# Split-precision channel mix: x and the block-diagonal weights as float32r high and low parts, prepared on the Scalar and GpSimd engines

A Trainium2 kernel in raw Bass, reviewed for correctness before it was run.

## The reference

~~~python
import numpy as np
import jax
import jax.numpy as jnp
def _softmax(x, axis=-1):
    return jax.nn.softmax(x, axis=axis)
def _gelu(x):
    return jax.nn.gelu(x, approximate=True)
def _silu(x):
    return jax.nn.silu(x)
def _sigmoid(x):
    return jax.nn.sigmoid(x)
def _layernorm(x, axis=-1, eps=1e-05):
    m = jnp.mean(x, axis=axis, keepdims=True)
    v = jnp.var(x, axis=axis, keepdims=True)
    return (x - m) / jnp.sqrt(v + eps)
def _scatter_add(tgt, idx, src, axis=0):
    return tgt.at[idx].add(src)
def _segment_sum(src, seg, n):
    return jax.ops.segment_sum(src, seg, n)
kernel_name = 'mk_adaln_ffn_d1_seqx_r8_947eaa'
def setup_inputs(seed: int=0):
    np.random.seed(seed)
    _w = jnp.asarray
    def _rec_inputs():
        import jax
        import jax.numpy as jnp
        _rk = jax.random.key(seed)
        x = -0.000125 + 0.9999 * jax.random.normal(jax.random.fold_in(_rk, 1), (128, 32, 512), jnp.float32)
        _lenS = 32 - jax.random.randint(jax.random.fold_in(_rk, 7), (128,), 0, max(1, 32 // 4) + 1, jnp.int32)
        _lenS2 = 32 - jax.random.randint(jax.random.fold_in(_rk, 8), (128,), 0, max(1, 32 // 4) + 1, jnp.int32)
        cond_128 = 0.0061147 + 1.02565 * jax.random.normal(jax.random.fold_in(_rk, 11), (128, 128), jnp.float32)
        return (x, cond_128)
    x, cond_128 = _rec_inputs()
    def _L0_cond_setup():
        import jax, jax.numpy as jnp
        import numpy as np
        K = 8
        T = 1.0
        D_EMBD = 128
        IN_C = 32
        OUT_C = 32
        BS = 32
        H = 512
        HID = 128
        key = jax.random.key(seed)
        ks = jax.random.split(key, 10)
        s = lambda fan_in: 1.0 / np.sqrt(fan_in)
        return {'x': jax.random.normal(ks[0], (BS, IN_C, H), dtype=jnp.float32), 'embedding': jax.random.normal(ks[1], (BS, D_EMBD), dtype=jnp.float32), 'W0': jax.random.normal(ks[2], (D_EMBD, HID), dtype=jnp.float32) * s(D_EMBD), 'b0': jnp.zeros((HID,), dtype=jnp.float32), 'W1': jax.random.normal(ks[3], (HID, HID), dtype=jnp.float32) * s(HID), 'b1': jnp.zeros((HID,), dtype=jnp.float32), 'W2': jax.random.normal(ks[4], (HID, K), dtype=jnp.float32) * s(HID), 'b2': jnp.zeros((K,), dtype=jnp.float32), 'weight': jax.random.normal(ks[5], (K, OUT_C, IN_C, 1), dtype=jnp.float32) * s(IN_C), 'bias_k': jax.random.normal(ks[6], (K, OUT_C), dtype=jnp.float32) * 0.1}
    _L0_cond_all = _L0_cond_setup()
    _L0_cond_in = {k: v for k, v in _L0_cond_all.items() if k in ('W0', 'b0', 'W1', 'b1', 'W2', 'b2', 'weight', 'bias_k')}
    del _L0_cond_all
    def _L0_ffn_setup():
        import jax, jax.numpy as jnp
        import numpy as np
        B, S, D, O, R, E = (4, 256, 512, 512, 16, 8)
        SCALING = 32.0 / 16.0
        key = jax.random.key(seed)
        ks = jax.random.split(key, 7)
        x = jax.random.normal(ks[0], (B, S, D), dtype=jnp.float32)
        W_base = jax.random.normal(ks[1], (O, D), dtype=jnp.float32) * 0.02
        b_base = jnp.zeros((O,), dtype=jnp.float32)
        A_w = jax.random.normal(ks[2], (R, D), dtype=jnp.float32) * 0.02
        B_w = jax.random.normal(ks[3], (O, R), dtype=jnp.float32) * 0.02
        router_w = jax.random.normal(ks[4], (E, D), dtype=jnp.float32) * 0.02
        cores = jax.random.normal(ks[5], (E, R, R), dtype=jnp.float32)
        return {'x': x, 'W_base': W_base, 'b_base': b_base, 'A_w': A_w, 'B_w': B_w, 'router_w': router_w, 'cores': cores}
    _L0_ffn_all = _L0_ffn_setup()
    _L0_ffn_in = {k: v for k, v in _L0_ffn_all.items() if k in ('W_base', 'b_base', 'A_w', 'B_w', 'router_w', 'cores')}
    del _L0_ffn_all
    return {'x': x, 'cond_128': cond_128, 'L0_cond_W0': _L0_cond_in['W0'], 'L0_cond_b0': _L0_cond_in['b0'], 'L0_cond_W1': _L0_cond_in['W1'], 'L0_cond_b1': _L0_cond_in['b1'], 'L0_cond_W2': _L0_cond_in['W2'], 'L0_cond_b2': _L0_cond_in['b2'], 'L0_cond_weight': _L0_cond_in['weight'], 'L0_cond_bias_k': _L0_cond_in['bias_k'], 'L0_ffn_W_base': _L0_ffn_in['W_base'], 'L0_ffn_b_base': _L0_ffn_in['b_base'], 'L0_ffn_A_w': _L0_ffn_in['A_w'], 'L0_ffn_B_w': _L0_ffn_in['B_w'], 'L0_ffn_router_w': _L0_ffn_in['router_w'], 'L0_ffn_cores': _L0_ffn_in['cores']}
def reference(x, cond_128, L0_cond_W0, L0_cond_b0, L0_cond_W1, L0_cond_b1, L0_cond_W2, L0_cond_b2, L0_cond_weight, L0_cond_bias_k, L0_ffn_W_base, L0_ffn_b_base, L0_ffn_A_w, L0_ffn_B_w, L0_ffn_router_w, L0_ffn_cores):
    import jax
    import jax.numpy as jnp
    def _L0_cond_ref(x, embedding, W0, b0, W1, b1, W2, b2, weight, bias_k):
        import jax, jax.numpy as jnp
        import numpy as np
        K = 8
        T = 1.0
        D_EMBD = 128
        IN_C = 32
        OUT_C = 32
        BS = 32
        H = 512
        HID = 128
        h = jax.nn.gelu(embedding @ W0 + b0, approximate=False)
        h = jax.nn.gelu(h @ W1 + b1, approximate=False)
        att = jax.nn.softmax((h @ W2 + b2) / T, axis=-1)
        agg_w = jnp.einsum('bk,koi->boi', att, weight[..., 0])
        agg_b = att @ bias_k
        out = jnp.einsum('boi,bih->boh', agg_w, x) + agg_b[:, :, None]
        return out
    def _L0_ffn_ref(x, W_base, b_base, A_w, B_w, router_w, cores):
        import jax, jax.numpy as jnp
        import numpy as np
        B, S, D, O, R, E = (4, 256, 512, 512, 16, 8)
        SCALING = 32.0 / 16.0
        result = jnp.einsum('bsd,od->bso', x, W_base) + b_base
        ax = jnp.einsum('bsd,rd->bsr', x, A_w)
        probs = jax.nn.softmax(jnp.einsum('bsd,ed->bse', x, router_w), axis=-1)
        per_expert = jnp.einsum('bsr,erq->bseq', ax, cores)
        mixed = jnp.einsum('bseq,bse->bsq', per_expert, probs)
        result = result + jnp.einsum('bsr,or->bso', mixed, B_w) * SCALING
        return result
    x = x + _L0_ffn_ref(_L0_cond_ref(x, cond_128, L0_cond_W0, L0_cond_b0, L0_cond_W1, L0_cond_b1, L0_cond_W2, L0_cond_b2, L0_cond_weight, L0_cond_bias_k), L0_ffn_W_base, L0_ffn_b_base, L0_ffn_A_w, L0_ffn_B_w, L0_ffn_router_w, L0_ffn_cores)
    return x
_drawn_inputs = setup_inputs
def setup_inputs(seed=0):
    import zlib
    import numpy as np
    out = dict(_drawn_inputs(seed))
    spreads = {'L0_cond_b0': (0.0, 0.8),
     'L0_cond_b1': (0.0, 0.683),
     'L0_cond_b2': (0.0, 0.648),
     'L0_ffn_b_base': (0.0, 0.1)}
    factors = {'L0_cond_bias_k': 3.347, 'L0_ffn_router_w': 8.0}
    for name, (base, spread) in spreads.items():
        noise = np.random.default_rng([zlib.crc32(name.encode()), seed]).standard_normal(out[name].shape)
        drawn = base * np.exp(spread * noise) if base else spread * noise
        out[name] = jnp.asarray(drawn.astype(out[name].dtype))
    for name, factor in factors.items():
        out[name] = (out[name] * factor).astype(out[name].dtype)
    return out
~~~

## The kernel before

This version passed the check below.

~~~python
from contextlib import ExitStack
import concourse.bass as bass
from concourse import mybir
F32 = mybir.dt.float32
F32R = mybir.dt.float32r
ALU = mybir.AluOpType
ACT = mybir.ActivationFunctionType
AX_X = mybir.AxisListType.X
P = 128
GROUP = 8
WARM = (9, 3, 2, 9, 4, 4, 0, 4)
def adaln_ffn(nc, x, cond, W0, b0, W1, b1, W2, b2, weight, bias_k, W_base, b_base, A_w, B_w,
              router_w, cores, out):
    BATCH, CH, D = x.shape
    KC = W2.shape[1]
    O = W_base.shape[0]
    E, R, _ = cores.shape
    SPT = P // CH
    TILES = BATCH * CH // P
    GROUPS = TILES // GROUP
    DC = D // P
    OH = O // 2
    SM = R + E
    COLS = (OH + SM, OH)
    SCALING = 2.0
    KW, KB = KC * CH * CH // P, KC * CH // P
    AC = 8
    STACK = 3 * KC
    assert E * R == P and O % 2 == 0 and D % P == 0 and TILES % GROUP == 0 and BATCH == P
    HIGH, MIDDLE, LOW, BIAS = 0, 32, 64, 96
    YBUFS = 4
    NBIAS = 5
    x_t = x.rearrange("(g j s) c d -> g j (s c) d", j=GROUP, s=SPT)
    out_t = out.rearrange("(g j s) c d -> g j (s c) d", j=GROUP, s=SPT)
    with ExitStack() as ctx:
        def sb(name, shape, dt=F32):
            return ctx.enter_context(nc.sbuf_tensor(name, shape, dt))
        def ps(name, shape):
            return ctx.enter_context(nc.psum_tensor(name, shape, F32))
        def sem(name):
            return ctx.enter_context(nc.semaphore(name))
        ident = sb("ident", [P, P])
        ones_r = sb("ones_r", [P, P], F32R)
        gelu_one = sb("gelu_one", [P, 1])
        cond_sb = sb("cond_sb", [P, P])
        condT = sb("condT", [P, P])
        W0_sb = sb("W0_sb", [P, P])
        W1_sb = sb("W1_sb", [P, P])
        W2_sb = sb("W2_sb", [P, KC])
        b0_col = sb("b0_col", [P, 1])
        b1_col = sb("b1_col", [P, 1])
        b2_bc = sb("b2_bc", [P, KC])
        h1T = sb("h1T", [P, P])
        h2T = sb("h2T", [P, P])
        clog = sb("clog", [P, KC])
        cnmax = sb("cnmax", [P, 1])
        cexp = sb("cexp", [P, KC])
        csum = sb("csum", [P, 1])
        crinv = sb("crinv", [P, 1])
        att = sb("att", [P, KC])
        att_h = sb("att_h", [P, KC], F32R)
        att3 = sb("att3", [P, 3, KC])
        attS = sb("attS", [STACK, P], F32R)
        kw = sb("kw", [P, KW])
        kw_h = sb("kw_h", [P, KW], F32R)
        kw_l = sb("kw_l", [P, KW], F32R)
        kb = sb("kb", [P, KB])
        kb_h = sb("kb_h", [P, KB], F32R)
        kb_l = sb("kb_l", [P, KB], F32R)
        kwS = sb("kwS", [STACK, CH + 1, CH], F32R)
        ablk = sb("ablk", [P, TILES, SPT, CH])
        aggb_hl = sb("aggb_hl", [P, 2, CH], F32R)
        aggb_col = sb("aggb_col", [P, TILES])
        bias_rows = sb("bias_rows", [P, TILES * P])
        Wb_sb = sb("Wb_sb", [P, O // P, D])
        ar_sb = sb("ar_sb", [SM, D])
        Bw_sb = sb("Bw_sb", [P, O // P, R])
        bb_row = sb("bb_row", [1, O])
        cores_sb = sb("cores_sb", [P, R])
        WT_h = sb("WT_h", [P, DC, 2, COLS[0]], F32R)
        WT_l = sb("WT_l", [P, DC, 2, COLS[0]], F32R)
        wsum_s = sb("wsum_s", [P, SM])
        wsum_parts = sb("wsum_parts", [P, O // P, DC])
        scrap = sb("scrap", [P, O // P, P])
        scrap_ar = sb("scrap_ar", [SM, D])
        wsum_col = sb("wsum_col", [P, O // P])
        wsum_a = sb("wsum_a", [SM, 1])
        wsum_hl = sb("wsum_hl", [O // P, 2, P], F32R)
        bb_hl = sb("bb_hl", [1, 2, O], F32R)
        core_h = sb("core_h", [P, BIAS], F32R)
        core_l = sb("core_l", [P, BIAS], F32R)
        tail_w = sb("tail_w", [P, O], F32R)
        x_sb = sb("x_sb", [P, GROUP, D])
        yT_h = sb("yT_h", [P, YBUFS, DC, P], F32R)
        yT_l = sb("yT_l", [P, YBUFS, DC, P], F32R)
        small = sb("small", [P, SM])
        nmax = sb("nmax", [P, 1])
        eprob = sb("eprob", [P, E])
        esum = sb("esum", [P, 1])
        rinv = sb("rinv", [P, 1])
        z = sb("z", [P, E, R])
        zT_h = sb("zT_h", [P, P], F32R)
        zT_l = sb("zT_l", [P, P], F32R)
        tail_s = sb("tail_s", [P, 2, P], F32R)
        out_sb = sb("out_sb", [P, GROUP, O])
        pm = [ps("pm0", [P, 2, 512]), ps("pm1", [P, 2, 512])]
        pq = ps("pq", [P, 2, 512])
        px = ps("px", [P, 512])
        pz = ps("pz", [P, 512])
        agg_banks = [pq[:], pm[1][:], pm[0][:], pq[:]]
        w_banks = [pm[0][:, 0], pm[0][:, 1], pm[1][:, 0], pm[1][:, 1]]
        arT = pz[:, P:P + DC * SM]
        bwT = pm[1][0:R, 1]
        wsumT = pm[1][0:O // P, 0, 0:P]
        wsum_bc = pz[:, 0:SM]
        def pm_of(g, j):
            return pq if last_tile(g, j) else pm[j % 2]
        def pzT(g, j):
            return (px if last_tile(g, j) else pz)[:, 0:P]
        def pmT(g, j):
            return (px if last_tile(g, j) else pz)[0:BIAS, P:2 * P]
        def yT_bank(g, j):
            return pq[:, 1] if is_tile(g, j, 1) else px[:]
        ld_cond, ld_w0, ld_w1, ld_w2 = sem("ld_cond"), sem("ld_w0"), sem("ld_w1"), sem("ld_w2")
        ld_b0, ld_b1, ld_b2, ld_kw, ld_kb = sem("ld_b0"), sem("ld_b1"), sem("ld_b2"), sem("ld_kw"), sem("ld_kb")
        ld_ar, ld_bw, ld_bb = sem("ld_ar"), sem("ld_bw"), sem("ld_bb")
        ld_wb = [sem(f"ld_wb{k}") for k in range(DC)]
        ld_cores = sem("ld_cores")
        ld_x = [sem(f"ld_x{j}") for j in range(GROUP)]
        stored = [sem(f"stored{j}") for j in range(GROUP)]
        rows_back = sem("rows_back")
        tail_rows = sem("tail_rows")
        ones_set, zeros_set, ablk_zero_d, ablk_zero_p = (
            sem("ones_set"), sem("zeros_set"), sem("ablk_zero_d"), sem("ablk_zero_p"))
        ident_ok, tail_s_set = sem("ident_ok"), sem("tail_s_set")
        condT_ps, condT_ok = sem("condT_ps"), sem("condT_ok")
        h1_ps, h1_ok, h2_ps, h2_ok = sem("h1_ps"), sem("h1_ok"), sem("h2_ps"), sem("h2_ok")
        clog_ps, clog_ok, cnmax_ok, cexp_ok = sem("clog_ps"), sem("clog_ok"), sem("cnmax_ok"), sem("cexp_ok")
        crinv_ok, att_ok, att3_ok, attT_ps, attS_ok = (
            sem("crinv_ok"), sem("att_ok"), sem("att3_ok"), sem("attT_ps"), sem("attS_ok"))
        kw_h_ok, kw_l_ok, kwS_back = sem("kw_h_ok"), sem("kw_l_ok"), sem("kwS_back")
        kb_h_ok, kb_l_ok, kbS_back = sem("kb_h_ok"), sem("kb_l_ok"), sem("kbS_back")
        aggw_ps, ablk_a, ablk_d = sem("aggw_ps"), sem("ablk_a"), sem("ablk_d")
        aggb_ps, aggb_hl_ok, aggb_col_ok = sem("aggb_ps"), sem("aggb_hl_ok"), sem("aggb_col_ok")
        arT_ps, arT_h_ok, arT_l_ok = sem("arT_ps"), sem("arT_h_ok"), sem("arT_l_ok")
        wT_ps, wT_h_ok, wT_l_ok = sem("wT_ps"), sem("wT_h_ok"), sem("wT_l_ok")
        wsum_parts_ok, wsum_last_ok, wsum_a_ok, wsum_col_ok, wsum_ps = (
            sem("wsum_parts_ok"), sem("wsum_last_ok"), sem("wsum_a_ok"), sem("wsum_col_ok"), sem("wsum_ps"))
        wsum_h_ok, wsum_l_ok, wsum_s_ok = sem("wsum_h_ok"), sem("wsum_l_ok"), sem("wsum_s_ok")
        bb_h_ok, bb_l_ok = sem("bb_h_ok"), sem("bb_l_ok")
        bwT_ps, bwT_h_ok, bwT_l_ok = sem("bwT_ps"), sem("bwT_h_ok"), sem("bwT_l_ok")
        core_h_ok, core_l_ok = sem("core_h_ok"), sem("core_l_ok")
        yT_ps, yT_h_ok = sem("yT_ps"), sem("yT_h_ok")
        yT_l_ok, y0_l_ok = sem("yT_l_ok"), sem("y0_l_ok")
        u_ps = sem("u_ps")
        small_ok, nmax_ok, eprob_ok, rinv_ok, z_ok = (
            sem("small_ok"), sem("nmax_ok"), sem("eprob_ok"), sem("rinv_ok"), sem("z_ok"))
        zT_ps, zT_h_ok, zT_l_ok = sem("zT_ps"), sem("zT_h_ok"), sem("zT_l_ok")
        mT_ps, mT_h_ok, mT_l_ok = sem("mT_ps"), sem("mT_h_ok"), sem("mT_l_ok")
        brow_ok = sem("brow_ok")
        tail_ps = [sem("tail_ps0"), sem("tail_ps1")]
        final_ok = [sem("final_ok0"), sem("final_ok1")]
        block = ctx.enter_context(nc.Block())
        def tile_of(g, j):
            return g * GROUP + j
        def nth_of_parity(g, j):
            return g * (GROUP // 2) + j // 2
        def wait_past(eng, semaphore, n):
            if not (isinstance(n, int) and n <= 0):
                eng.wait_ge(semaphore, n)
        def back(g, j, n):
            return (g, j - n) if j >= n else (g - 1, j - n + GROUP)
        def ahead(g, j, n):
            return (g, j + n) if j + n < GROUP else (g + 1, j + n - GROUP)
        def real(g, j):
            return not isinstance(g, int) or 0 <= tile_of(g, j) < TILES
        def is_tile(g, j, t):
            return isinstance(g, int) and tile_of(g, j) == t
        def first(g, j):
            return is_tile(g, j, 0)
        def last_tile(g, j):
            return is_tile(g, j, TILES - 1)
        def run(eng, step, closing=None):
            for j in range(GROUP):
                step(0, j)
            with eng.Fori(1, GROUPS - 1) as g:
                for j in range(GROUP):
                    step(g, j)
            for j in range(GROUP - 2 if closing else GROUP):
                step(GROUPS - 1, j)
            if closing:
                closing(*((GROUPS - 1, GROUP - n) for n in (3, 2, 1)))
        @block.sync
        def _(sp):
            def load_wb(k):
                sp.dma_start(Wb_sb[:, :, k * P:(k + 1) * P],
                             W_base[:, k * P:(k + 1) * P].rearrange("(c p) d -> p c d", p=P)).then_inc(ld_wb[k], 16)
            def stack_kw(n, part):
                sp.dma_start(kwS[n * KC:(n + 1) * KC, 0:CH, :].bitcast(F32), part[:].bitcast(F32)).then_inc(kwS_back, 16)
            def stack_kb(n, part):
                sp.dma_start(kwS[n * KC:(n + 1) * KC, CH, :].bitcast(F32), part[:].bitcast(F32)).then_inc(kbS_back, 16)
            def load_x(g, j):
                sp.dma_start(x_sb[:, j, :], x_t[g, j]).then_inc(ld_x[j], 16)
            sp.dma_start(cond_sb[:], cond).then_inc(ld_cond, 16)
            sp.dma_start(W0_sb[:], W0).then_inc(ld_w0, 16)
            sp.dma_start(kw[:], weight.rearrange("k (h o) i one -> (k h) (o i one)", h=P // KC)).then_inc(ld_kw, 16)
            sp.dma_start(W1_sb[:], W1).then_inc(ld_w1, 16)
            load_wb(0)
            sp.wait_ge(kw_h_ok, 1)
            stack_kw(0, kw_h)
            stack_kw(1, kw_h)
            sp.wait_ge(kw_l_ok, 1)
            stack_kw(2, kw_l)
            load_wb(1)
            load_wb(2)
            load_wb(3)
            load_x(0, 0)
            load_x(0, 1)
            sp.wait_ge(kb_h_ok, 1)
            stack_kb(0, kb_h)
            stack_kb(1, kb_h)
            sp.wait_ge(kb_l_ok, 1)
            stack_kb(2, kb_l)
            load_x(0, 2)
            load_x(0, 3)
            sp.wait_ge(aggb_hl_ok, 2)
            for r, part in enumerate((0, 1, 0)):
                sp.dma_start(bias_rows[BIAS + r:BIAS + r + 1, :],
                             aggb_hl[:, part, :].bitcast(F32)).then_inc(rows_back, 16)
            sp.wait_ge(zeros_set, 1)
            sp.wait_ge(bb_l_ok, 1)
            sp.dma_start(tail_w[BIAS + 3:BIAS + NBIAS, :].bitcast(F32),
                         bb_hl[:].rearrange("p r o -> p (r o)").bitcast(F32)).then_inc(tail_rows, 16)
            load_x(0, 4)
            sp.wait_ge(wsum_h_ok, 1)
            sp.wait_ge(wsum_l_ok, 1)
            for r, part in enumerate((0, 0, 1)):
                sp.dma_start(tail_w[BIAS + r:BIAS + r + 1, :].bitcast(F32),
                             wsum_hl[:, part, :].bitcast(F32)).then_inc(tail_rows, 16)
            for j in range(5, GROUP):
                load_x(0, j)
            def store(g, j):
                n = nth_of_parity(g, j)
                if last_tile(g, j):
                    for h in range(2):
                        cols = slice(h * OH, (h + 1) * OH)
                        sp.wait_ge(final_ok[j % 2], n + h + 1)
                        sp.dma_start(out_t[g, j][:, cols], out_sb[:, j, cols]).then_inc(stored[j], 16)
                else:
                    sp.wait_ge(final_ok[j % 2], n + 1)
                    sp.dma_start(out_t[g, j], out_sb[:, j, :]).then_inc(stored[j], 16)
            def step(g, j):
                if real(g, j):
                    store(g, j)
                    if real(g + 1, j):
                        sp.wait_ge(yT_ps, tile_of(g, j) + 1)
                        load_x(g + 1, j)
            run(sp, step)
            for j in range(GROUP):
                sp.wait_ge(stored[j], 16 * (GROUPS + (1 if j == GROUP - 1 else 0)))
        @block.gpsimd
        def _(pool):
            pool.memset(ident[:], 0.0).then_inc(ident_ok, 1)
            pool.wait_ge(ident_ok, 1)
            pool.affine_select(out=ident[:], in_=ident[:], compare_op=ALU.not_equal, fill=1.0, base=0,
                               pattern=[[-1, P]], channel_multiplier=1).then_inc(ident_ok, 1)
            pool.dma_start(b0_col[:], b0.unsqueeze(1)).then_inc(ld_b0, 16)
            pool.dma_start(b1_col[:], b1.unsqueeze(1)).then_inc(ld_b1, 16)
            pool.dma_start(W2_sb[:], W2).then_inc(ld_w2, 16)
            pool.dma_start(b2_bc[:], b2.unsqueeze(0).to_broadcast([P, KC])).then_inc(ld_b2, 16)
            pool.dma_start(kb[:], bias_k.rearrange("k (h o) -> (k h) o", h=P // KC)).then_inc(ld_kb, 16)
            pool.wait_ge(ident_ok, 2)
            pool.memset(ablk[:, TILES // 2:TILES], 0.0).then_inc(ablk_zero_p, 1)
            pool.dma_start(ar_sb[0:R, :], A_w).then_inc(ld_ar, 16)
            pool.dma_start(ar_sb[R:SM, :], router_w).then_inc(ld_ar, 16)
            pool.dma_start(Bw_sb[:], B_w.rearrange("(c p) r -> p c r", p=P)).then_inc(ld_bw, 16)
            pool.dma_start(bb_row[:], b_base.unsqueeze(0)).then_inc(ld_bb, 16)
            pool.dma_start(cores_sb[:], cores.rearrange("e r q -> (e r) q")).then_inc(ld_cores, 16)
            pool.wait_ge(ablk_zero_p, 1)
            pool.memset(core_h[:].bitcast(F32), 0.0)
            pool.memset(core_l[:].bitcast(F32), 0.0)
            pool.memset(tail_w[:].bitcast(F32), 0.0).then_inc(zeros_set, 1)
            pool.wait_ge(zeros_set, 1)
            pool.memset(tail_s[BIAS:P].bitcast(F32), 1.0).then_inc(tail_s_set, 1)
            pool.wait_ge(tail_s_set, 1)
            pool.wait_ge(ld_bb, 16)
            pool.tensor_copy(bb_hl[0:1, 0, :], bb_row[:]).then_inc(bb_h_ok, 1)
            pool.wait_ge(bb_h_ok, 1)
            pool.tensor_tensor(bb_hl[0:1, 1, :], bb_row[:], bb_hl[0:1, 0, :].bitcast(F32),
                               ALU.subtract).then_inc(bb_l_ok, 1)
            pool.wait_ge(bb_l_ok, 1)
            pool.wait_ge(rows_back, 16 * 3)
            def bias_rows_of(g, j):
                m = tile_of(g, j)
                par = j % 2
                wait_past(pool, brow_ok, m)
                wait_past(pool, tail_ps[par], 2 * nth_of_parity(g, j))
                pool.tensor_copy(tail_s[BIAS:BIAS + 3, par, :],
                                 bias_rows[BIAS:BIAS + 3, bass.ds(m * P, P)]).then_inc(brow_ok, 1)
            for j in range(GROUP):
                bias_rows_of(0, j)
            with pool.Fori(1, GROUPS) as g:
                for j in range(GROUP):
                    bias_rows_of(g, j)
        @block.tensor
        def _(pe):
            def mix(g, j):
                t = tile_of(g, j)
                pe.wait_ge(ld_x[j], 16 * (g + 1))
                if not is_tile(g, j, 1):
                    wait_past(pe, yT_l_ok, t - 1)
                moving = ablk[:, bass.ds(t, 1), :, :].rearrange("p t s o -> p (t s o)")
                for k in range(DC):
                    last = pe.matmul(yT_bank(g, j)[:, k * P:(k + 1) * P], x_sb[:, j, k * P:(k + 1) * P], moving,
                                     start=True, stop=True)
                last.then_inc(yT_ps, 1)
            def product(g, j, half, k0=0, k1=DC):
                par = j % 2
                if half == 0 and not last_tile(g, j):
                    wait_past(pe, final_ok[par], nth_of_parity(g, j))
                for k in range(k0, k1):
                    if first(g, j) and half == 0:
                        pe.wait_ge(y0_l_ok, k // (DC // 2) + 1)
                        pe.wait_ge(wT_l_ok, k + 1)
                    for n, (s, w) in enumerate(((yT_h, WT_h), (yT_h, WT_l), (yT_l, WT_h))):
                        last = pe.matmul(pm_of(g, j)[:, half, 0:COLS[half]], s[:, j % YBUFS, k, :],
                                         w[:, k, half, 0:COLS[half]],
                                         start=(k == 0 and n == 0), stop=(k == DC - 1 and n == 2))
                if half == 0:
                    last.then_inc(u_ps, 1)
            def z_transpose(g, j):
                m = tile_of(g, j)
                pe.wait_ge(z_ok, m + 1)
                pe.transpose(pzT(g, j), z[:].rearrange("p e r -> p (e r)"), ident[:]).then_inc(zT_ps, 1)
            def core_product(g, j):
                pe.wait_ge(zT_l_ok, tile_of(g, j) + 1)
                for n, (s, w) in enumerate(((core_h, zT_h), (core_h, zT_l), (core_l, zT_h))):
                    last = pe.matmul(pmT(g, j), s[:], w[:], start=(n == 0), stop=(n == 2))
                last.then_inc(mT_ps, 1)
            def tail(g, j):
                m = tile_of(g, j)
                par = j % 2
                pe.wait_ge(mT_l_ok, m + 1)
                for half in range(2):
                    pe.matmul(pm_of(g, j)[:, half, 0:OH], tail_s[:, par, :],
                              tail_w[:, half * OH:(half + 1) * OH],
                              start=False, stop=True, skip_group_check=True).then_inc(tail_ps[par], 1)
            def keep_busy(n, bank=pq[:, 0]):
                for _ in range(n):
                    pe.transpose(bank[:, 0:P], ident[:], ident[:])
            def transposes_w(k):
                pe.wait_ge(ld_wb[k], 16)
                for c in range(O // P):
                    last = pe.transpose(w_banks[k][:, c * P:(c + 1) * P],
                                        Wb_sb[:, c, k * P:(k + 1) * P], ident[:])
                last.then_inc(wT_ps, 1)
            pe.wait_ge(ident_ok, 2)
            keep_busy(WARM[0])
            pe.wait_ge(ld_cond, 16)
            pe.transpose(pz[:, 0:P], cond_sb[:], ident[:]).then_inc(condT_ps, 1)
            keep_busy(WARM[1])
            pe.wait_ge(ld_w0, 16)
            pe.wait_ge(condT_ok, 1)
            pe.matmul(pz[:, P:2 * P], W0_sb[:], condT[:], start=True, stop=True).then_inc(h1_ps, 1)
            keep_busy(WARM[2])
            pe.wait_ge(ld_w1, 16)
            pe.wait_ge(h1_ok, 1)
            pe.matmul(pz[:, 0:P], W1_sb[:], h1T[:], start=True, stop=True).then_inc(h2_ps, 1)
            keep_busy(WARM[7])
            pe.wait_ge(ld_w2, 16)
            pe.wait_ge(h2_ok, 1)
            pe.matmul(pz[:, P:P + KC], h2T[:], W2_sb[:], start=True, stop=True).then_inc(clog_ps, 1)
            transposes_w(0)
            keep_busy(WARM[3])
            pe.wait_ge(att3_ok, 2)
            pe.transpose(pz[0:STACK, 0:P], att3[:].rearrange("p n k -> p (n k)"), ident[:]).then_inc(attT_ps, 1)
            transposes_w(1)
            pe.wait_ge(kwS_back, 16 * 3)
            pe.wait_ge(attS_ok, 1)
            for n, banks in enumerate(agg_banks):
                if n == 2:
                    keep_busy(WARM[4], px)
                    pe.wait_ge(wT_l_ok, 2)
                if n == 3:
                    keep_busy(WARM[5], px)
                    pe.wait_ge(ablk_a, 1)
                for c in range(AC):
                    last = pe.matmul(banks[0:CH, c // 4, (c % 4) * P:(c % 4 + 1) * P], kwS[:, n * AC + c, :], attS[:],
                                     start=True, stop=True)
                last.then_inc(aggw_ps, 1)
            pe.wait_ge(ablk_d, 1)
            transposes_w(2)
            transposes_w(3)
            pe.wait_ge(ld_ar, 32)
            for k in range(DC):
                last = pe.transpose(arT[:, k * SM:(k + 1) * SM], ar_sb[:, k * P:(k + 1) * P], ident[0:SM, 0:SM])
            last.then_inc(arT_ps, 1)
            keep_busy(WARM[6], px)
            pe.wait_ge(ablk_a, 3)
            pe.wait_ge(ablk_d, 2)
            mix(0, 0)
            mix(0, 1)
            pe.wait_ge(arT_l_ok, 1)
            pe.wait_ge(kbS_back, 16 * 3)
            pe.matmul(pz[:, 2 * P:2 * P + CH], attS[:], kwS[:, CH, :], start=True, stop=True)
            pe.matmul(pz[0:CH, 3 * P:4 * P], kwS[:, CH, :], attS[:], start=True, stop=True)
            pe.wait_ge(wsum_a_ok, 1)
            pe.matmul(wsum_bc, wsum_a[:].to_broadcast([SM, P]), ident[0:SM, 0:SM],
                      start=True, stop=True).then_inc(aggb_ps, 1)
            def transposes_bw():
                pe.wait_ge(ld_bw, 16)
                for c in range(O // P):
                    last = pe.transpose(bwT[:, c * P:(c + 1) * P], Bw_sb[:, c, :], ident[:])
                last.then_inc(bwT_ps, 1)
            def column_sums():
                pe.wait_ge(wsum_col_ok, 1)
                pe.transpose(wsumT, wsum_col[:], ident[:]).then_inc(wsum_ps, 1)
            def step(g, j):
                r = back(g, j, 1)
                if first(*r):
                    pe.wait_ge(wsum_l_ok, 1)
                    pe.wait_ge(yT_l_ok, 1)
                product(g, j, 0)
                if first(g, j):
                    transposes_bw()
                if first(*r):
                    pe.wait_ge(core_l_ok, 1)
                if real(*r):
                    core_product(*r)
                mix(*ahead(g, j, 2))
                if first(g, j):
                    column_sums()
                if first(*r):
                    pe.wait_ge(tail_rows, 64)
                if first(*r):
                    pe.wait_ge(bwT_l_ok, 1)
                product(g, j, 1, 0, 1)
                if real(*r):
                    tail(*r)
                product(g, j, 1, 1, DC)
                if first(g, j):
                    pe.wait_ge(aggb_col_ok, SPT)
                z_transpose(g, j)
            def closing(y, a, b):
                product(*a, 0)
                core_product(*y)
                product(*b, 0)
                tail(*y)
                z_transpose(*a)
                product(*a, 1)
                core_product(*a)
                z_transpose(*b)
                product(*b, 1, 0, DC // 2)
                tail(*a)
                core_product(*b)
                product(*b, 1, DC // 2, DC)
                tail(*b)
            run(pe, step, closing)
        @block.scalar
        def _(act):
            def high_yT(g, j):
                act.wait_ge(yT_ps, tile_of(g, j) + 1)
                act.activation(yT_h[:, j % YBUFS].rearrange("p c t -> p (c t)"), yT_bank(g, j), ACT.Copy).then_inc(yT_h_ok, 1)
            def exps(g, j):
                act.wait_ge(nmax_ok, tile_of(g, j) + 1)
                act.activation(eprob[:], small[:, R:SM], ACT.Exp, bias=nmax[:, 0:1],
                               accum_out=esum[:, 0:1]).then_inc(eprob_ok, 1)
            def high_zT(g, j):
                act.wait_ge(zT_ps, tile_of(g, j) + 1)
                act.activation(zT_h[:], pzT(g, j), ACT.Copy).then_inc(zT_h_ok, 1)
            def high_mT(g, j):
                act.wait_ge(mT_ps, tile_of(g, j) + 1)
                wait_past(act, tail_ps[j % 2], 2 * nth_of_parity(g, j))
                act.activation(tail_s[0:BIAS, j % 2, :], pmT(g, j), ACT.Copy).then_inc(mT_h_ok, 1)
            def high_w(k):
                act.wait_ge(wT_ps, k + 1)
                act.activation(WT_h[:, k, :, 0:OH], w_banks[k].rearrange("p (h o) -> p h o", h=2),
                               ACT.Copy).then_inc(wT_h_ok, 1)
            def block_diagonal(n, b0=0, b1=2):
                act.wait_ge(aggw_ps, n + 1)
                c0, c1 = n * AC + b0 * AC // 2, n * AC + b1 * AC // 2
                from_ps = agg_banks[n][0:CH, b0:b1].rearrange("p b (c t s) -> p t (b c) s", c=AC // 2, s=SPT)
                for s in range(SPT):
                    last = act.activation(ablk[s * CH:(s + 1) * CH, :, s, c0:c1], from_ps[:, :, :, s],
                                          ACT.Copy)
                last.then_inc(ablk_a, 1)
            act.wait_ge(ones_set, 1)
            act.activation(gelu_one[:], ones_r[:, 0:1].bitcast(F32), ACT.Gelu)
            act.wait_ge(ld_b0, 16)
            act.wait_ge(h1_ps, 1)
            act.activation(h1T[:], pz[:, P:2 * P], ACT.Gelu, bias=b0_col[:, 0:1]).then_inc(h1_ok, 1)
            act.wait_ge(ld_b1, 16)
            act.wait_ge(h2_ps, 1)
            act.activation(h2T[:], pz[:, 0:P], ACT.Gelu, bias=b1_col[:, 0:1]).then_inc(h2_ok, 1)
            act.wait_ge(cnmax_ok, 1)
            act.activation(cexp[:], clog[:], ACT.Exp, bias=cnmax[:, 0:1], accum_out=csum[:, 0:1]).then_inc(cexp_ok, 1)
            high_w(0)
            act.wait_ge(attT_ps, 1)
            act.activation(attS[:], pz[0:STACK, 0:P], ACT.Copy).then_inc(attS_ok, 1)
            high_w(1)
            act.wait_ge(ablk_zero_d, 1)
            act.wait_ge(ablk_zero_p, 1)
            block_diagonal(0)
            block_diagonal(2)
            block_diagonal(3, 0, 1)
            high_w(2)
            high_w(3)
            act.wait_ge(arT_ps, 1)
            act.activation(WT_h[:, :, 0, OH:OH + SM], arT.rearrange("p (c s) -> p c s", c=DC),
                           ACT.Copy).then_inc(arT_h_ok, 1)
            act.activation(scrap_ar[:], ar_sb[:], ACT.Copy,
                           accum_out=wsum_a[:, 0:1]).then_inc(wsum_a_ok, 1)
            high_yT(0, 0)
            high_yT(0, 1)
            act.wait_ge(ld_wb[DC - 1], 16)
            for c in range(O // P):
                act.activation(scrap[:, c, :], Wb_sb[:, c, (DC - 1) * P:DC * P], ACT.Copy,
                               accum_out=wsum_parts[:, c, DC - 1:DC]).then_inc(wsum_last_ok, 1)
            def low_rank_weights():
                act.wait_ge(bwT_ps, 1)
                act.wait_ge(zeros_set, 1)
                for row in (HIGH, MIDDLE):
                    act.activation(tail_w[row:row + R, :], bwT, ACT.Copy,
                                   scale=SCALING).then_inc(bwT_h_ok, 1)
                act.wait_ge(ld_cores, 16)
                act.activation(core_h[:].rearrange("p (n c) -> p n c", n=3)[:, :, 0:R],
                               cores_sb[:].unsqueeze(1).to_broadcast([P, 3, R]), ACT.Copy).then_inc(core_h_ok, 1)
            def step(g, j):
                r = back(g, j, 1)
                if real(*r):
                    high_zT(*r)
                    high_mT(*r)
                exps(g, j)
                if first(g, j):
                    act.wait_ge(wsum_ps, 1)
                    act.activation(wsum_hl[:, 0, :], wsumT, ACT.Copy).then_inc(wsum_h_ok, 1)
                high_yT(*ahead(g, j, 2))
                if first(g, j):
                    low_rank_weights()
            def closing(y, a, b):
                high_zT(*y)
                high_mT(*y)
                exps(*a)
                high_zT(*a)
                exps(*b)
                high_mT(*a)
                high_zT(*b)
                high_mT(*b)
            run(act, step, closing)
        @block.vector
        def _(dve):
            def low(out_, whole, high):
                return dve.tensor_tensor(out_, whole, high.bitcast(F32), ALU.subtract)
            def low_yT(g, j):
                dve.wait_ge(yT_h_ok, tile_of(g, j) + 1)
                low(yT_l[:, j % YBUFS].rearrange("p c t -> p (c t)"), yT_bank(g, j),
                    yT_h[:, j % YBUFS].rearrange("p c t -> p (c t)")).then_inc(yT_l_ok, 1)
            def small_columns(g, j):
                m = tile_of(g, j)
                wait_past(dve, z_ok, m)
                dve.wait_ge(u_ps, m + 1)
                dve.scalar_tensor_tensor(out=small[:], in0=wsum_s[:], scalar=aggb_col[:, bass.ds(m, 1)],
                                         in1=pm_of(g, j)[:, 0, OH:OH + SM],
                                         op0=ALU.mult, op1=ALU.add).then_inc(small_ok, 1)
                dve.wait_ge(small_ok, m + 1)
                dve.tensor_reduce(nmax[:], small[:, R:SM], AX_X, ALU.max, negate=True).then_inc(nmax_ok, 1)
            def routed(g, j):
                m = tile_of(g, j)
                dve.wait_ge(eprob_ok, m + 1)
                dve.reciprocal(rinv[:], esum[:]).then_inc(rinv_ok, 1)
                wait_past(dve, zT_ps, m)
                dve.wait_ge(rinv_ok, m + 1)
                dve.scalar_tensor_tensor(out=z[:], in0=small[:, 0:R].unsqueeze(1).to_broadcast([P, E, R]),
                                         scalar=rinv[:, 0:1], in1=eprob[:].unsqueeze(2).to_broadcast([P, E, R]),
                                         op0=ALU.mult, op1=ALU.mult).then_inc(z_ok, 1)
            def low_zT(g, j):
                dve.wait_ge(zT_h_ok, tile_of(g, j) + 1)
                low(zT_l[:], pzT(g, j), zT_h[:]).then_inc(zT_l_ok, 1)
            def low_mT(g, j):
                dve.wait_ge(brow_ok, tile_of(g, j) + 1)
                dve.wait_ge(mT_h_ok, tile_of(g, j) + 1)
                low(tail_s[MIDDLE:MIDDLE + R, j % 2, :], pmT(g, j)[MIDDLE:MIDDLE + R, :],
                    tail_s[MIDDLE:MIDDLE + R, j % 2, :]).then_inc(mT_l_ok, 1)
            def final(g, j):
                par = j % 2
                n = nth_of_parity(g, j)
                wait_past(dve, stored[j], 16 * g)
                if last_tile(g, j):
                    for h in range(2):
                        cols = slice(h * OH, (h + 1) * OH)
                        dve.wait_ge(tail_ps[par], 2 * n + h + 1)
                        dve.tensor_tensor(out_sb[:, j, cols], pm_of(g, j)[:, h, 0:OH], x_sb[:, j, cols],
                                          ALU.add).then_inc(final_ok[par], 1)
                else:
                    dve.wait_ge(tail_ps[par], 2 * (n + 1))
                    dve.tensor_tensor(out_sb[:, j, :].rearrange("p (h o) -> p h o", h=2), pm_of(g, j)[:, :, 0:OH],
                                      x_sb[:, j, :].rearrange("p (h o) -> p h o", h=2),
                                      ALU.add).then_inc(final_ok[par], 1)
            def low_w(k):
                dve.wait_ge(wT_h_ok, k + 1)
                low(WT_l[:, k, :, 0:OH], w_banks[k].rearrange("p (h o) -> p h o", h=2),
                    WT_h[:, k, :, 0:OH]).then_inc(wT_l_ok, 1)
            def sum_w(k):
                dve.wait_ge(ld_wb[k], 16)
                dve.tensor_reduce(wsum_parts[:, :, k], Wb_sb[:, :, k * P:(k + 1) * P], AX_X,
                                  ALU.add).then_inc(wsum_parts_ok, 1)
            def block_diagonal(n, b0=0, b1=2):
                dve.wait_ge(aggw_ps, n + 1)
                c0, c1 = n * AC + b0 * AC // 2, n * AC + b1 * AC // 2
                from_ps = agg_banks[n][0:CH, b0:b1].rearrange("p b (c t s) -> p t (b c) s", c=AC // 2, s=SPT)
                for s in range(SPT):
                    last = dve.tensor_copy(ablk[s * CH:(s + 1) * CH, :, s, c0:c1], from_ps[:, :, :, s])
                last.then_inc(ablk_d, 1)
            dve.memset(ones_r[:].bitcast(F32), 1.0).then_inc(ones_set, 1)
            dve.memset(ablk[:, 0:TILES // 2], 0.0).then_inc(ablk_zero_d, 1)
            dve.wait_ge(condT_ps, 1)
            dve.tensor_copy(condT[:], pz[:, 0:P]).then_inc(condT_ok, 1)
            dve.wait_ge(ld_kw, 16)
            dve.tensor_copy(kw_h[:], kw[:]).then_inc(kw_h_ok, 1)
            dve.wait_ge(kw_h_ok, 1)
            low(kw_l[:], kw[:], kw_h[:]).then_inc(kw_l_ok, 1)
            sum_w(0)
            dve.wait_ge(ld_b2, 16)
            dve.wait_ge(clog_ps, 1)
            dve.tensor_tensor(clog[:], pz[:, P:P + KC], b2_bc[:], ALU.add).then_inc(clog_ok, 1)
            dve.wait_ge(clog_ok, 1)
            dve.tensor_reduce(cnmax[:], clog[:], AX_X, ALU.max, negate=True).then_inc(cnmax_ok, 1)
            dve.wait_ge(cexp_ok, 1)
            dve.reciprocal(crinv[:], csum[:]).then_inc(crinv_ok, 1)
            dve.wait_ge(crinv_ok, 1)
            dve.tensor_scalar(att_h[:], cexp[:], crinv[:, 0:1], None, ALU.mult).then_inc(att_ok, 1)
            dve.tensor_scalar(att[:], cexp[:], crinv[:, 0:1], None, ALU.mult).then_inc(att_ok, 1)
            dve.wait_ge(att_ok, 2)
            dve.tensor_copy(att3[:, 0::2, :], att_h[:].bitcast(F32).unsqueeze(1).to_broadcast([P, 2, KC])
                            ).then_inc(att3_ok, 1)
            low(att3[:, 1, :], att[:], att_h[:]).then_inc(att3_ok, 1)
            low_w(0)
            dve.wait_ge(ld_kb, 16)
            dve.tensor_copy(kb_h[:], kb[:]).then_inc(kb_h_ok, 1)
            dve.wait_ge(kb_h_ok, 1)
            low(kb_l[:], kb[:], kb_h[:]).then_inc(kb_l_ok, 1)
            sum_w(1)
            low_w(1)
            dve.wait_ge(ablk_zero_d, 1)
            dve.wait_ge(ablk_zero_p, 1)
            block_diagonal(1)
            sum_w(2)
            block_diagonal(3, 1, 2)
            low_w(2)
            low_w(3)
            dve.wait_ge(arT_h_ok, 1)
            low(WT_l[:, :, 0, OH:OH + SM], arT.rearrange("p (c s) -> p c s", c=DC),
                WT_h[:, :, 0, OH:OH + SM]).then_inc(arT_l_ok, 1)
            dve.wait_ge(yT_h_ok, 1)
            for c in (0, DC // 2):
                low(yT_l[:, 0, c:c + DC // 2].rearrange("p c t -> p (c t)"), px[:, c * P:(c + DC // 2) * P],
                    yT_h[:, 0, c:c + DC // 2].rearrange("p c t -> p (c t)")).then_inc(y0_l_ok, 1)
            dve.wait_ge(aggb_ps, 1)
            dve.tensor_copy(aggb_hl[:, 0, :], pz[:, 2 * P:2 * P + CH]).then_inc(aggb_hl_ok, 1)
            dve.wait_ge(aggb_hl_ok, 1)
            low(aggb_hl[:, 1, :], pz[:, 2 * P:2 * P + CH], aggb_hl[:, 0, :]).then_inc(aggb_hl_ok, 1)
            for s in range(SPT):
                dve.tensor_copy(aggb_col[s * CH:(s + 1) * CH, :],
                                pz[0:CH, 3 * P:4 * P].rearrange("p (t s) -> p s t", s=SPT)[:, s, :]
                                ).then_inc(aggb_col_ok, 1)
            dve.tensor_copy(wsum_s[:], wsum_bc).then_inc(wsum_s_ok, 1)
            low_yT(0, 1)
            dve.wait_ge(wsum_parts_ok, DC - 1)
            dve.wait_ge(wsum_last_ok, O // P)
            dve.tensor_reduce(wsum_col[:], wsum_parts[:], AX_X, ALU.add).then_inc(wsum_col_ok, 1)
            dve.wait_ge(wsum_s_ok, 1)
            dve.wait_ge(aggb_col_ok, SPT)
            def low_rank_weights():
                dve.wait_ge(bwT_h_ok, 2)
                dve.scalar_tensor_tensor(out=tail_w[LOW:LOW + R, :], in0=bwT, scalar=SCALING,
                                         in1=tail_w[HIGH:HIGH + R, :].bitcast(F32),
                                         op0=ALU.mult, op1=ALU.subtract).then_inc(bwT_l_ok, 1)
                dve.wait_ge(core_h_ok, 1)
                low(core_l[:, 0:R], cores_sb[:], core_h[:, 0:R])
                for row in (MIDDLE, LOW):
                    last = low(core_l[:, row:row + R], cores_sb[:], core_h[:, 0:R])
                last.then_inc(core_l_ok, 1)
            def step(g, j):
                r = back(g, j, 1)
                if real(*r):
                    low_zT(*r)
                small_columns(g, j)
                if real(*r):
                    low_mT(*r)
                if first(g, j):
                    dve.wait_ge(wsum_h_ok, 1)
                    low(wsum_hl[:, 1, :], wsumT, wsum_hl[:, 0, :]).then_inc(wsum_l_ok, 1)
                routed(g, j)
                if real(*r):
                    final(*r)
                low_yT(*ahead(g, j, 2))
                if first(g, j):
                    low_rank_weights()
            def closing(y, a, b):
                low_zT(*y)
                small_columns(*a)
                low_mT(*y)
                routed(*a)
                small_columns(*b)
                low_zT(*a)
                routed(*b)
                final(*y)
                low_mT(*a)
                low_zT(*b)
                final(*a)
                low_mT(*b)
                final(*b)
            run(dve, step, closing)
_INS = ['x', 'cond_128', 'L0_cond_W0', 'L0_cond_b0', 'L0_cond_W1', 'L0_cond_b1', 'L0_cond_W2', 'L0_cond_b2',
        'L0_cond_weight', 'L0_cond_bias_k', 'L0_ffn_W_base', 'L0_ffn_b_base', 'L0_ffn_A_w', 'L0_ffn_B_w',
        'L0_ffn_router_w', 'L0_ffn_cores']
def kernel(**inputs):
    import numpy as _np
    import concourse.bacc as _bacc
    from concourse import mybir as _mybir
    from concourse.bass_utils import run_bass_kernel_spmd as _run
    nc = _bacc.Bacc("TRN2", target_bir_lowering=False, num_devices=1)
    arrays, args = {}, []
    for name in _INS:
        a = _np.ascontiguousarray(inputs[name])
        arrays[f"in_{name}_dram"] = a
        args.append(nc.dram_tensor(f"in_{name}_dram", a.shape, _mybir.dt.from_np(a.dtype), kind="ExternalInput").ap())
    out = nc.dram_tensor("out_0_dram", inputs['x'].shape, _mybir.dt.float32, kind="ExternalOutput").ap()
    adaln_ffn(nc, *args, out)
    r = _run(nc, [arrays], core_ids=[0])
    return r.results[0]["out_0_dram"]
~~~

## The change

From tile 4 onward the channel-mix matmul stops using float32 operands. It uses three float32r products instead (high·high, high·low, low·high), the scheme the kernel already uses for its other products. ScalarE writes the rounded high parts three tiles ahead and GpSimd subtracts to get the low parts. Both results go into two-slot buffers indexed by tile parity. The first four tiles keep the float32 path so that the prologue does not wait for the new stages.

~~~diff
--- before.py
+++ after.py
@@ -27,8 +27,9 @@
     AC = 8
     STACK = 3 * KC
     assert E * R == P and O % 2 == 0 and D % P == 0 and TILES % GROUP == 0 and BATCH == P
     HIGH, MIDDLE, LOW, BIAS = 0, 32, 64, 96
+    UNSPLIT = 4
     YBUFS = 4
     NBIAS = 5
     x_t = x.rearrange("(g j s) c d -> g j (s c) d", j=GROUP, s=SPT)
     out_t = out.rearrange("(g j s) c d -> g j (s c) d", j=GROUP, s=SPT)
@@ -90,8 +91,12 @@
         core_h = sb("core_h", [P, BIAS], F32R)
         core_l = sb("core_l", [P, BIAS], F32R)
         tail_w = sb("tail_w", [P, O], F32R)
         x_sb = sb("x_sb", [P, GROUP, D])
+        x_h = sb("x_h", [P, 2, D], F32R)
+        x_l = sb("x_l", [P, 2, D], F32R)
+        ablk_h = sb("ablk_h", [P, 2, P], F32R)
+        ablk_l = sb("ablk_l", [P, 2, P], F32R)
         yT_h = sb("yT_h", [P, YBUFS, DC, P], F32R)
         yT_l = sb("yT_l", [P, YBUFS, DC, P], F32R)
         small = sb("small", [P, SM])
         nmax = sb("nmax", [P, 1])
@@ -149,8 +154,9 @@
         wsum_h_ok, wsum_l_ok, wsum_s_ok = sem("wsum_h_ok"), sem("wsum_l_ok"), sem("wsum_s_ok")
         bb_h_ok, bb_l_ok = sem("bb_h_ok"), sem("bb_l_ok")
         bwT_ps, bwT_h_ok, bwT_l_ok = sem("bwT_ps"), sem("bwT_h_ok"), sem("bwT_l_ok")
         core_h_ok, core_l_ok = sem("core_h_ok"), sem("core_l_ok")
+        mix_h_ok, x_l_ok, mix_l_ok = sem("mix_h_ok"), sem("x_l_ok"), sem("mix_l_ok")
         yT_ps, yT_h_ok = sem("yT_ps"), sem("yT_h_ok")
         yT_l_ok, y0_l_ok = sem("yT_l_ok"), sem("y0_l_ok")
         u_ps = sem("u_ps")
         small_ok, nmax_ok, eprob_ok, rinv_ok, z_ok = (
@@ -175,8 +181,12 @@
         def real(g, j):
             return not isinstance(g, int) or 0 <= tile_of(g, j) < TILES
         def is_tile(g, j, t):
             return isinstance(g, int) and tile_of(g, j) == t
+        def is_split(g, j):
+            return not isinstance(g, int) or UNSPLIT <= tile_of(g, j) < TILES
+        def ablk_of(g, j):
+            return ablk[:, bass.ds(tile_of(g, j), 1), :, :].rearrange("p t s o -> p (t s o)")
         def first(g, j):
             return is_tile(g, j, 0)
         def last_tile(g, j):
             return is_tile(g, j, TILES - 1)
@@ -292,28 +302,49 @@
             pool.wait_ge(rows_back, 16 * 3)
             def bias_rows_of(g, j):
                 m = tile_of(g, j)
                 par = j % 2
-                wait_past(pool, brow_ok, m)
+                if is_split(*ahead(g, j, 2)):
+                    pool.wait_ge(mix_l_ok, m + 3 - UNSPLIT)
+                else:
+                    wait_past(pool, brow_ok, m)
                 wait_past(pool, tail_ps[par], 2 * nth_of_parity(g, j))
                 pool.tensor_copy(tail_s[BIAS:BIAS + 3, par, :],
                                  bias_rows[BIAS:BIAS + 3, bass.ds(m * P, P)]).then_inc(brow_ok, 1)
-            for j in range(GROUP):
-                bias_rows_of(0, j)
-            with pool.Fori(1, GROUPS) as g:
-                for j in range(GROUP):
-                    bias_rows_of(g, j)
+            def low_mix(g, j):
+                par = j % 2
+                n = tile_of(g, j) + 1 - UNSPLIT
+                pool.wait_ge(mix_h_ok, n)
+                pool.tensor_tensor(x_l[:, par, :], x_sb[:, j, :], x_h[:, par, :].bitcast(F32),
+                                   ALU.subtract).then_inc(x_l_ok, 1)
+                pool.wait_ge(x_l_ok, n)
+                pool.tensor_tensor(ablk_l[:, par, :], ablk_of(g, j), ablk_h[:, par, :].bitcast(F32),
+                                   ALU.subtract).then_inc(mix_l_ok, 1)
+            def step(g, j):
+                bias_rows_of(g, j)
+                if is_split(*ahead(g, j, 3)):
+                    pool.wait_ge(brow_ok, tile_of(g, j) + 1)
+                    low_mix(*ahead(g, j, 3))
+            run(pool, step)
         @block.tensor
         def _(pe):
             def mix(g, j):
                 t = tile_of(g, j)
-                pe.wait_ge(ld_x[j], 16 * (g + 1))
+                if is_split(g, j):
+                    pe.wait_ge(mix_l_ok, t + 1 - UNSPLIT)
+                else:
+                    pe.wait_ge(ld_x[j], 16 * (g + 1))
                 if not is_tile(g, j, 1):
                     wait_past(pe, yT_l_ok, t - 1)
-                moving = ablk[:, bass.ds(t, 1), :, :].rearrange("p t s o -> p (t s o)")
+                par = j % 2
+                if is_split(g, j):
+                    terms = [(x_h[:, par], ablk_h[:, par]), (x_h[:, par], ablk_l[:, par]), (x_l[:, par], ablk_h[:, par])]
+                else:
+                    terms = [(x_sb[:, j], ablk_of(g, j))]
                 for k in range(DC):
-                    last = pe.matmul(yT_bank(g, j)[:, k * P:(k + 1) * P], x_sb[:, j, k * P:(k + 1) * P], moving,
-                                     start=True, stop=True)
+                    for n, (stationary, moving) in enumerate(terms):
+                        last = pe.matmul(yT_bank(g, j)[:, k * P:(k + 1) * P], stationary[:, k * P:(k + 1) * P], moving,
+                                         start=(n == 0), stop=(n == len(terms) - 1))
                 last.then_inc(yT_ps, 1)
             def product(g, j, half, k0=0, k1=DC):
                 par = j % 2
                 if half == 0 and not last_tile(g, j):
@@ -471,8 +502,12 @@
             def high_mT(g, j):
                 act.wait_ge(mT_ps, tile_of(g, j) + 1)
                 wait_past(act, tail_ps[j % 2], 2 * nth_of_parity(g, j))
                 act.activation(tail_s[0:BIAS, j % 2, :], pmT(g, j), ACT.Copy).then_inc(mT_h_ok, 1)
+            def high_mix(g, j):
+                act.wait_ge(ld_x[j], 16 * (g + 1))
+                act.activation(x_h[:, j % 2, :], x_sb[:, j, :], ACT.Copy)
+                act.activation(ablk_h[:, j % 2, :], ablk_of(g, j), ACT.Copy).then_inc(mix_h_ok, 1)
             def high_w(k):
                 act.wait_ge(wT_ps, k + 1)
                 act.activation(WT_h[:, k, :, 0:OH], w_banks[k].rearrange("p (h o) -> p h o", h=2),
                                ACT.Copy).then_inc(wT_h_ok, 1)
@@ -528,8 +563,11 @@
             def step(g, j):
                 r = back(g, j, 1)
                 if real(*r):
                     high_zT(*r)
+                if is_split(*ahead(g, j, 3)):
+                    high_mix(*ahead(g, j, 3))
+                if real(*r):
                     high_mT(*r)
                 exps(g, j)
                 if first(g, j):
                     act.wait_ge(wsum_ps, 1)
~~~

## The check

The check is the build for the chip, then a run in the instruction-level simulator with its race detector on. The run must end, and the outputs must be finite and agree with the reference within bounds. The ways it can end:

A. it passes
B. a data race: two accesses to the same memory (SBUF, PSUM or DRAM) that nothing orders, a PSUM bank conflict among them
C. a semaphore race: a wait that different increments can meet, or an increment or clear that is not ordered with a wait and can change what the wait sees
D. deadlock or hang: instructions wait on each other for ever, whether the build finds the cycle, the simulator stops, or the run times out
E. NaN or inf turns up in an output or on the way
F. wrong values: finite, but they differ from the reference by more than the check allows
G. a read of memory that was never written or still holds another tile's data, or an access out of bounds
H. the build refuses the kernel: no space, an operand or instruction that the hardware rules do not allow, or a check of the builder such as low-precision accumulation
I. the chip stops the program with an error

## The review, before the run

Geometry: `TILES` = 32, `GROUP` = 8, `GROUPS` = 4, so tiles 4 to 31 are split, 28 in all. In step t, ScalarE runs `high_mix(t+3)`, GpSimd runs `low_mix(t+3)` and TensorE runs `mix(t+2)`.

**Reuse of the two-slot buffers (least trusted).** `high_mix(t+3)` overwrites `x_h[par]` and `ablk_h[par]`, last used by tile t+1. ScalarE has no explicit wait for that reuse.
- Step t-1 on ScalarE ended with `high_yT(*ahead(g, j, 2))`, which is tile t+1 and waits `yT_ps` ≥ t+2. That increment sits on the last matmul of `mix(t+1)`, so TensorE has finished reading.
- `mix(t+1)` had itself waited for `mix_l_ok`, so GpSimd's reads of the same slot are finished too.
- GpSimd overwrites `x_l` and `ablk_l` only after `mix_h_ok` for tile t+3. ScalarE raises that after the same observation, so these slots are free as well.

**Data into the matmul.**
- ScalarE waits `ld_x[j]`, and its second activation raises `mix_h_ok`. The first activation carries no increment, but it is earlier on the same in-order engine. `block_diagonal` already relies on this.
- GpSimd waits `mix_h_ok`, then its own `x_l_ok`, then raises `mix_l_ok`. TensorE's wait on `mix_l_ok` therefore covers all four operands.
- `ablk` is also written by VectorE. ScalarE first reads it for tile 4 in step 1, after `yT_ps` ≥ 1, and `mix(0, 0)` had waited for `ablk_a` 3 and `ablk_d` 2. Safe.

**Reload of `x_sb`.** SP waits `final_ok` and `yT_ps` ≥ t+1 before `load_x(g + 1, j)`. The second wait follows the ScalarE and GpSimd reads through TensorE. Safe.

**Counts.**
- `high_mix(4)` makes `mix_h_ok` 1, and n = 4+1-4 = 1. Tile 31 gives 28.
- In `bias_rows_of`, m = 2 waits `mix_l_ok` ≥ 1, from `low_mix(4)` in GpSimd step 1.
- m = 8 waits 7, m = 24 waits 23 and m = 29 waits 28; each equals the count after the previous step. m = 30 and 31 return to `brow_ok`.
- `brow_ok` ≥ m+1 is awaited before each `low_mix`, so GpSimd still waits after every signalling instruction.
- Each new semaphore is raised by one engine only.

**Trips.** `run(pool, step)` covers group 0, the loop over groups 1 and 2, and all of group 3. The furthest `ahead(…, 3)` in the loop is tile 26. ScalarE's last `high_mix` is tile 31 in step 28. TensorE's last `mix` is in step 29, before `closing`.

**Deadlock.**
- TensorE step t needs GpSimd step t-1. That needs `tail(t-3)` (TensorE step t-2) and ScalarE step t-1 past `high_zT(t-2)` (end of TensorE step t-2). Every edge points backwards.
- `load_x(0, 4)` needs only prologue events.
- `load_x(0, 5)` needs `wsum_l_ok` from VectorE step 0, and ScalarE first asks for it in step 2.
- Later loads follow `final(t-5)`, several steps earlier.

**PSUM.** For each k, the three matmuls open and close one group before the next k starts, so clearing the bank's bits at the next `start` harms nothing already finished. This matches the zero-region rule in the Trainium skill's "PSUM — Partial Sum Buffer". Bank reuse of `px` still rests on `yT_l_ok` ≥ t-1, which is unchanged.

**Build.** The new buffers add 10 KiB per partition to roughly 135 KiB, inside the usable space. There are three more semaphores. Both matmul operands are F32R and were written as F32R. GpSimd touches SBUF only. A register-offset input on ScalarE is new here; other engines already use the form.

**Numerics.** The dropped low·low term is second order, and the same split already serves the main product. `x_h` is never read for tiles 0 to 3.

A 88%, B 4%, C 2%, D 2%, E 0.5%, F 1.5%, G 0.5%, H 1.5%, I 0%.

Forecast: A

## The result

The version passed the check.

## An earlier try

An earlier version of this change failed with a data race:

~~~text
RaceCondition: Serialization hazard (Pool instruction with Q7 core 0 reading SBUF partitions 96-111 then Pool instruction with Q7 core 6 reading SBUF partitions 96-111): the earlier instruction is Pool instruction #26 and engine Pool is only synchronized with Pool instructions through #25 when the current instruction issues; two Q7 cores both reading, or both writing, the same 16 SBUF partitions at the same time can corrupt data and hang the Pool engine (seen on trn2 hardware). Make the Pool engine wait for the earlier instruction's completion before it issues the current one.
Earlier instruction:
I-315 :  PL TensorCopy wait:S[brow_ok]>=1 out=[dt.float32r@tail_s_set+24704:[[256, 3], [1, 128]]] in=[dt.float32@bias_rows_set+393344:[[4096, 3], [1, 128]]]  update:S[brow_ok]++1
Current instruction:
I-317 :  PL TensorTensor wait:S[mix_h_ok]>=1 out=[dt.float32r@x_l_set:[[1024, 128], [1, 512]]] in=[dt.float32@x_sb_set+2048:[[4096, 128], [1, 512]], dt.float32@x_h_set:[[1024, 128], [1, 512]]] op=AluOpType.subtract 
~~~

From that version to this one:

~~~diff
--- before.py
+++ after.py
@@ -155,7 +155,7 @@
         bb_h_ok, bb_l_ok = sem("bb_h_ok"), sem("bb_l_ok")
         bwT_ps, bwT_h_ok, bwT_l_ok = sem("bwT_ps"), sem("bwT_h_ok"), sem("bwT_l_ok")
         core_h_ok, core_l_ok = sem("core_h_ok"), sem("core_l_ok")
-        mix_h_ok, mix_l_ok = sem("mix_h_ok"), sem("mix_l_ok")
+        mix_h_ok, x_l_ok, mix_l_ok = sem("mix_h_ok"), sem("x_l_ok"), sem("mix_l_ok")
         yT_ps, yT_h_ok = sem("yT_ps"), sem("yT_h_ok")
         yT_l_ok, y0_l_ok = sem("yT_l_ok"), sem("y0_l_ok")
         u_ps = sem("u_ps")
@@ -303,19 +303,26 @@
             def bias_rows_of(g, j):
                 m = tile_of(g, j)
                 par = j % 2
-                wait_past(pool, brow_ok, m)
+                if is_split(*ahead(g, j, 2)):
+                    pool.wait_ge(mix_l_ok, m + 3 - UNSPLIT)
+                else:
+                    wait_past(pool, brow_ok, m)
                 wait_past(pool, tail_ps[par], 2 * nth_of_parity(g, j))
                 pool.tensor_copy(tail_s[BIAS:BIAS + 3, par, :],
                                  bias_rows[BIAS:BIAS + 3, bass.ds(m * P, P)]).then_inc(brow_ok, 1)
             def low_mix(g, j):
                 par = j % 2
-                pool.wait_ge(mix_h_ok, tile_of(g, j) + 1 - UNSPLIT)
-                pool.tensor_tensor(x_l[:, par, :], x_sb[:, j, :], x_h[:, par, :].bitcast(F32), ALU.subtract)
+                n = tile_of(g, j) + 1 - UNSPLIT
+                pool.wait_ge(mix_h_ok, n)
+                pool.tensor_tensor(x_l[:, par, :], x_sb[:, j, :], x_h[:, par, :].bitcast(F32),
+                                   ALU.subtract).then_inc(x_l_ok, 1)
+                pool.wait_ge(x_l_ok, n)
                 pool.tensor_tensor(ablk_l[:, par, :], ablk_of(g, j), ablk_h[:, par, :].bitcast(F32),
                                    ALU.subtract).then_inc(mix_l_ok, 1)
             def step(g, j):
                 bias_rows_of(g, j)
                 if is_split(*ahead(g, j, 3)):
+                    pool.wait_ge(brow_ok, tile_of(g, j) + 1)
                     low_mix(*ahead(g, j, 3))
             run(pool, step)
         @block.tensor
~~~

## Which parts matter

Each of these was run through the same check:

- the change without its part at lines 296 to 304 (from `wait_past(pool, brow_ok, m)`) of the kernel before: deadlocked ("DeadlockException: Deadlock detected! / simulate(): machine quiescent with 13 timeline(s) still parked — deadlock: /   core 0 I-1853: parked on SemWait { wait: SyncWait { sync_type: semaphore, id: 192, ant_name: Some("yT_ps"), wait_mode: sem_ge_imm, wait_value: Some(5), wait_reg: None }, receive_overhead_ns: 8 }")
- the change without its part at lines 309 to 315 (from `pe.wait_ge(ld_x[j], 16 * (g + 1))`) of the kernel before: failed with a data race ("RaceCondition: Single-core race (core 0) / WRITE(x_h) without proper synchronization with prior op READ(x_h) which is Pool instruction #27, but this WRITE is only synchronized with Pool instructions through #26. / Prior Instruction I-318 :  PL TensorTensor wait:S[mix_h_ok]>=1 out=[dt.float32r@x_l_set:[[1024, 128], [1, 512]]] in=[dt.float32@x_sb_set+2048:[[4096, 128], [1, 512]], dt.float32@x_h_set:[[1024, 128], [1, 512]]] op=AluOpType.subtract  update:S[x_l_ok]++1")

## Why

The change adds four two-slot buffers shared by three engines, and the orders between them close.

**GpSimd after GpSimd.** An earlier try failed here. Its message pairs I-315 with I-317.
- I-315 waits `brow_ok` ≥ 1 and writes at 24704 = 96·256 + 128. That is the bias copy for tile 1, slot 1.
- I-317 waits `mix_h_ok` ≥ 1 and reads `x_sb` at 2048 = 4·512. That is the low part of `x` for tile 4.
- Both read within partitions 96-111, through different Q7 cores, with no wait between them for I-315's completion. The message puts the three-partition copy's read on core 0 and the 128-partition subtract's read of those partitions on core 6.

This version places `pool.wait_ge(brow_ok, tile_of(g, j) + 1)` between them. The reverse pair, `low_mix` and then the next bias copy, is covered by `pool.wait_ge(mix_l_ok, m + 3 - UNSPLIT)`. At m = 2 that is 1, which `low_mix` of tile 4 raised. At m = 29 it is 28, the last increment.

The third addition, `pool.wait_ge(x_l_ok, n)`, makes GpSimd wait between its two subtracts. TensorE never waits for `x_l_ok`; it relies on `mix_l_ok` before it reads `x_l`. The later try added all three waits at once, so which of them the check requires beyond the reported pair is not run.

**ScalarE over its own slot.** `high_mix` has no wait for earlier readers of the slot. Tiles 4 and 6 share slot 0.
- ScalarE writes tile 6 in step 3, after step 2 ended in `high_yT` for tile 4, which waits `yT_ps` ≥ 5.
- The last matmul of tile 4's mix raises that.
- The mix began with `pe.wait_ge(mix_l_ok, t + 1 - UNSPLIT)`, so GpSimd's reads of the slot had finished.

The run without the `mix` part puts the float32 mix back for every tile, so TensorE neither takes that wait nor reads `x_h`. It fails on a write of `x_h` against Pool #27, the `x_l` subtract for tile 4, with the writer synchronised only through #26. The compute instruction just before that subtract in GpSimd's code is tile 1's bias copy. ScalarE knows that copy through `brow_ok`, `low_mT` and the tail. In this kernel the order over `x_h` therefore runs through TensorE's wait, even though GpSimd is the reader at risk in that run.

**Reload of `x_sb`.** Split tiles are no longer read from `x_sb` by TensorE, but ScalarE and GpSimd do read it. SP's old `sp.wait_ge(yT_ps, tile_of(g, j) + 1)` still covers them, because the mix waits for `mix_l_ok`.

**Producer and count.** The run without the GpSimd part has no code that raises `mix_l_ok`.
- In step 2, TensorE reaches `mix` of tile 4 after `core_product` of tile 1 and waits there for 1.
- In its own step 2, ScalarE passes `high_mix` of tile 5 and ends at `high_yT` of tile 4, which waits `yT_ps` ≥ 5.
- TensorE holds that increment, and nobody can release TensorE.

SP also waits for 5, but only after storing tile 4, which it cannot reach. So the printed wait is ScalarE's. This run shows that the producer is needed. It does not test the individual thresholds.

**PSUM and numerics.** The three products for each `k` start and stop before the next `k`, so no two groups of the mix are open at once. The pass shows the values within bounds. How much margin the dropped low·low product leaves, and whether the change is faster, are not run.

## On a chip

The tool message and the Trainium skill's "GPSIMD Engine Reference" both make GpSimd ordering between Q7 cores a concern on silicon, and this version waits between each consecutive pair in its steady loop. Whether the chip rounds the ScalarE and GpSimd float32r parts as the simulator does, and what the added GpSimd waits cost, rests on nothing shown.

## The review in hindsight

The forecast was right. The deciding step was the reuse argument: "`mix(t+1)` had itself waited for `mix_l_ok`, so GpSimd's reads of the same slot are finished too." The run without the `mix` part fails on exactly that order over `x_h`, and the review had named that reuse the least trusted place.

The other decisive line stands under the counts: "so GpSimd still waits after every signalling instruction." For the instructions of the steps it holds wherever another one follows, and those waits are what separates this version from the earlier try. The real flaw is that it gives no reason. It never says that a three-partition copy and a 128-partition subtract can reach the same partitions through different Q7 cores. It therefore reads as bookkeeping, although a version lacking these waits failed with a race. The thresholds it worked out, 1 at m = 2 and 28 at m = 29, were correct.

## What to carry to other kernels

When a new instruction is put on the GpSimd queue between existing ones, check for a completion wait on both sides of it, even where the instructions only read the same partitions. Program order does not order the Q7 cores against each other, and a copy over few partitions may reach them through another core than a full-width operation does. When a buffer's writer has no wait of its own, follow the chain that frees the slot through every reader. Removing the wait in a third engine can break it.
